# A change to a kernel

A Trainium2 kernel in raw Bass. Each change is traced through the code before it is run; then its result is given, and at the end why.

## The kernel

This version passes the check below. Parts that the changes do not touch are left out, as marked.

~~~python
from contextlib import ExitStack
import concourse.bass as bass
from concourse import mybir
F32 = mybir.dt.float32
F32R = mybir.dt.float32r
F16 = mybir.dt.float16
BF16 = mybir.dt.bfloat16
ALU = mybir.AluOpType
ACT = mybir.ActivationFunctionType
AX_X = mybir.AxisListType.X
P = 128
B, L, D = 4, 1024, 256
KD = D // P
F = 1024
KF = F // P
N = 512
NC = L // N
NS = 16
E = 8
# ... lines 20 to 22 left out
LIMIT = 7.0
ALPHA = 1.702
# ... lines 25 to 30 stand in the diff
    ("h_filter", 8), ("g_filter", 8), ("h_synth", 8), ("g_synth", 8), ("gamma", 2), ("beta", 2),
    ("w1_s", 8), ("w2_s", 8), ("h1_s", 8), ("h2_s", 8), ("w3_s", 2), ("ln1_g", 2), ("ln1_b", 2),
    ("bd", 2), ("A_log", 32), ("D", 2), ("ln2_g", 2), ("ln2_b", 2), ("b1", 8), ("b2", 2),
    ("norm_w", 2), ("bbc", 1),
):
    PACK[_name] = (_at, _at + _width)
# ... lines 37 to 48 stand in the diff
LAG = 2
LAG_DOWN = 5
# ... lines 51 to 58 left out
    def __init__(self, sem, layer, per, unit=1):
        self.sem, self.layer, self.per, self.unit = sem, layer, per, unit
# ... lines 61 to 66 left out
    def at(self, b, k):
        return (b + 1 + self.layer) * self.batch + k * self.unit
class Wave:
    def __init__(self, tag, place, at, y0, sqb, rsb, xr):
# ... lines 71 to 84 left out
        self.qt = buf("qt", 2048, [P, 2, D])
        self.vt = buf("vt", 2048, [P, 2, D])
# ... lines 87 to 94 left out
def build(nc, a):
    ctx = ExitStack()
    with ctx:
        def sb(name, shape, dt):
            return ctx.enter_context(nc.sbuf_tensor(name, shape, dt))
        w1 = sb("w1", [P, KD, F], F16)
# ... lines 101 to 109 stand in the diff
        gx = sb("gx", [P, KD, L], F32)
        x2 = sb("x2", [P, KD, L], F32)
        xb = sb("xb", [P, KD, L], BF16)
        so = sb("so", [P, KD, L], F32)
        pk = sb("pk", [P, PACKED], F32)
# ... lines 115 to 121 stand in the diff
        s_g1 = sb("s_g1", [P, KF], F32)
        s_g2 = sb("s_g2", [P, KF], F32)
        mbias16 = sb("mbias16", [P, E, 2, KD], BF16)
        mbias = sb("mbias", [P, E, 2, KD], F32)
# ... lines 126 to 137 stand in the diff
        first = sb("first", [P, NJ, E], F32)
        second = sb("second", [P, NJ, E], F32)
        gtmp = sb("gtmp", [P, NJ, E], F32)
        gm1 = sb("gm1", [P, NJ], F32)
        gm2 = sb("gm2", [P, NJ], F32)
        gix = sb("gix", [P, NJ], F32)
# ... lines 144 to 150 stand in the diff
            sb(name, [P, size // 4], F32)
            def place(name, at, shape, dt):
                return nc.alloc_sbuf_tensor_at(name, shape, dt, offset=base + at)
            return place
# ... lines 155 to 161 stand in the diff
        rs0 = r1("rs0", 49152, [P, N], F32)
        wave = Wave("", r1, 0, 43008, 33792, 18432, 38912)
        wave0 = Wave("_0", r2, 0, 34816, 43008, 31744, 0)
        gate = r1("gate", 0, [P, NB, N], F32)
# ... lines 166 to 172 stand in the diff
        xn1_0 = r1("xn1_0", 43008, [P, KD, N], F32)
# ... lines 174 to 180 stand in the diff
        zt = r2("zt", 43008, [P, KD, N], F32)
# ... lines 182 to 190 stand in the diff
        nrm = [r2("nrm_0", 6144, [P, KD, N], F32), r2("nrm_1", 0, [P, KD, N], F32)]
        hff = r2("hff", 10240, [P, 2, N], F32)
        wf1 = r2("wf1", 43008, [P, KD, F], F32)
        nf = r2("nf", 14336, [P, NC, KD, N], BF16)
        mw1 = r2("mw1", 18432, [P, E, KD, 2, D], BF16)
        mw2 = r2("mw2", 34816, [P, E, KD, D], BF16)
        def ps(name):
            return ctx.enter_context(nc.psum_tensor(name, [P, 2, N], F32))
        psy, psf = ps("psy"), ps("psf")
        psu = ctx.enter_context(nc.psum_tensor("psu", [P, 4, N], F32))
        psg, psb = psu[:, 0:2], psu[:, 2:4]
        def row_bank(n):
            return 2 - n % 2
        def input_banks(n):
            return psu[:, 1:3] if n % 2 == 0 else psu[:, 2:0:-1]
        def col(name, k=0, w=1):
            lo, hi = PACK[name]
            return pk[:, lo + k:lo + k + w]
# ... lines 209 to 212 left out
        xn1 = [xn1_0[:], chunk(so, 1)]
        hb = [psf[:, 1], psg[:, 0]]
        lin_bank = [(psf[:, 1], psf[:, 1]), (psy[:, 0], psy[:, 0])]
        lf_bank = [psy[:, 0], psf[:, 0]]
        def kv_bank(w):
            return psg[:, 0] if w is wave else psb[:, 0]
        def lb_bank(w):
            return psf[:, 1] if w is wave else psg[:, 1]
        def both(t):
            return t.rearrange("p (o n) -> p o n", o=1).broadcast_to([P, KD, t.shape[-1]])
        def last8(t):
            return t.rearrange("p (j o) -> p j o", o=1).broadcast_to([P, NJ, E])
# ... lines 225 to 227 left out
        def sig(name, per, unit=1):
            s = Signal(ctx.enter_context(nc.semaphore(name)), layer, per, unit)
            signals.append(s)
            return s
        def one(name):
            return ctx.enter_context(nc.semaphore(name))
        packs_in = one("packs_in")
        w12_in = one("w12_in")
        h1_in = one("h1_in")
        h2_in = one("h2_in")
        w3_in = one("w3_in")
        wl1_in = one("wl1_in")
        b2_in = one("b2_in")
        pool_const = one("pool_const")
# ... lines 242 to 247 stand in the diff
        li_sq = sig("li_sq", NC)
        li_var = sig("li_var", NC)
# ... lines 250 to 262 left out
        g1_hi = sig("g1_hi", NC * KF)
        g1_lo = sig("g1_lo", NC * KF)
        g2_mm = sig("g2_mm", NC * KF)
        g2_f = sig("g2_f", NC * KF)
        g2_hi = sig("g2_hi", NC * KF)
        g2_lo = sig("g2_lo", NC * KF)
        w3_mm = sig("w3_mm", NC * KF)
        signals = signals_late
        gate0 = sig("gate0", NC)
        conv = sig("conv", 88)
# ... lines 273 to 300 left out
        le_step = sig("le_step", LE_STEPS * NC)
# ... lines 302 to 340 left out
        gate_step = sig("gate_step", GATE_STEPS)
        gate_d = sig("gate_d", 1)
# ... lines 343 to 349 stand in the diff
        p1_mm = sig("p1_mm", Q)
# ... lines 351 to 364 left out
        arrived = one("arrived")
        released = {e: one(f"released_{e}") for e in ("pool", "act", "pe", "dve")}
# ... lines 367 to 377 left out
        def tasks(step):
            lo, hi = (ends[-1] * s / NS for s in (step, step + 1))
            return [task for task in range(3 * KF) if lo <= ends[task] < hi]
        def halves(step, late):
            lo, hi = (ends[-1] * s / (2 * NS) for s in (2 * step + late, 2 * step + late + 1))
# ... lines 383 to 386 left out
        def _(sp):
# ... lines 388 to 422 left out
            sp.dma_start(wbc[:], a["wbc"]).then_inc(wl1_in, 16)
# ... lines 424 to 456 left out
        def _(pool):
# ... lines 458 to 460 left out
            def const(ins):
                nonlocal k
                k += 1
                ins.then_inc(pool_const, 1)
                pool.wait_ge(pool_const, k)
            const(pool.memset(ident[:], 0.0))
            const(pool.affine_select(out=ident[:], in_=ident[:], compare_op=ALU.not_equal, fill=1.0,
                                     base=0, pattern=[[-1, P]], channel_multiplier=1))
            const(pool.memset(headmask[:], 1.0))
            hm = headmask[:].rearrange("p (h d) -> p h d", d=HEAD)
            const(pool.affine_select(out=hm, in_=hm, compare_op=ALU.is_ge, fill=0.0, base=0,
                                     pattern=[[-HEAD, P // HEAD], [0, HEAD]], channel_multiplier=1))
            const(pool.affine_select(out=hm, in_=hm, compare_op=ALU.is_ge, fill=0.0, base=HEAD - 1,
                                     pattern=[[HEAD, P // HEAD], [0, HEAD]], channel_multiplier=-1))
            for e in range(E):
                const(pool.memset(rank[:, :, e:e + 1], float(E - e)))
            const(pool.memset(comb[:], 0.0))
            assert k == POOL_CONST
            pool.wait_ge(x_in[0].sem, x_in[0].at(0, 1))
            pool.dma_start(h1w[:], a["h1"]).then_inc(h1_in, 16)
# ... lines 481 to 488 stand in the diff
            def ffn_task(b, c, task):
                kind, m = divmod(task, KF)
                k = c * KF + m
                if kind == 0:
                    pool.wait_ge(h_hi.sem, h_hi.at(b, k + 1))
                    pool.tensor_tensor(hp[:, 1, m], tf[:, m % 2], hp[:, 0, m], ALU.subtract)\
# ... lines 495 to 502 stand in the diff
                pool.wait_ge(y_acc.sem, y_acc.at(b, k))
                out = chunk(gx, c) if n < NS - 1 else chunk(so, c)
                pool.tensor_tensor(out, chunk(gx, c), sy[:, n % 2], ALU.add).then_inc(y_acc.sem, 1)
            def l0_out(b, c, w):
# ... lines 507 to 511 left out
                pool.tensor_tensor(chunk(gx, c), chunk(gx, c), w.xr[:], ALU.add).then_inc(x2n.sem, 1)
# ... lines 513 to 519 left out
            def expert_low(b, r):
                pool.wait_ge(ahi_done.sem, ahi_done.at(b, r + 1))
                pool.tensor_tensor(ap2[:, r % NB, 1], af[:, r % NB], ap2[:, r % NB, 0], ALU.subtract)\
                    .then_inc(alo_done.sem, 1)
            def expert_out(b, c, ahead):
# ... lines 525 to 530 left out
                pool.tensor_tensor(outc[:], outc[:], chunk(x2, c), ALU.add).then_inc(out_ready.sem, 1)
# ... lines 532 to 577 left out
        def _(act):
# ... lines 579 to 582 left out
            def split_input(b, c):
# ... lines 584 to 586 left out
                act.activation(xp[:, 0], xn_chunk(c), ACT.Copy).then_inc(li_hi.sem, 1)
            def l0_square(b, c):
                act.wait_ge(li_cen.sem, li_cen.at(b, c + 1))
                if c == 0:
                    act.wait_ge(le_step.sem, le_step.at(b - 1, LE_STEPS - 1))
# ... lines 592 to 595 left out
            def l0_std(b, c):
# ... lines 597 to 599 left out
                act.activation(rs0[:], rs0[:], ACT.Exp, scale=-0.5).then_inc(li_rstd.sem, 1)
            def ffn_task(b, c, task):
                kind, m = divmod(task, KF)
                k = c * KF + m
                if kind == 0:
# ... lines 605 to 612 left out
                    act.activation(sa[:, m % 2], bank[:, 0], ACT.Silu, scale=col("w1_s", m))\
                        .then_inc(silu_a.sem, 1)
                elif kind == 1:
# ... lines 616 to 620 left out
                    act.activation(tf[:, m % 2], psf[:, m % 2], ACT.Gelu, scale=s_g1[:, m:m + 1])\
                        .then_inc(g1_f.sem, 1)
                else:
# ... lines 624 to 626 left out
                    else:
                        act.wait_ge(g2_lo.sem, g2_lo.at(b, k - 1))
                    act.activation(tf[:, m % 2], psf[:, m % 2], ACT.Gelu, scale=s_g2[:, m:m + 1])\
                        .then_inc(g2_f.sem, 1)
            def ffn_high(b, c, task):
                kind, m = divmod(task, KF)
                k = c * KF + m
                if kind == 0:
# ... lines 635 to 637 left out
                    act.activation(hp[:, 0, m], tf[:, m % 2], ACT.Copy).then_inc(h_hi.sem, 1)
                elif kind == 1:
                    act.wait_ge(g1_f.sem, g1_f.at(b, k + 1))
                    if m == 0:
                        act.wait_ge(g2_mm.sem, g2_mm.at(b, c * KF))
                    act.activation(g1p[:, 0, m], tf[:, m % 2], ACT.Copy, scale=G_UP).then_inc(g1_hi.sem, 1)
# ... lines 644 to 656 stand in the diff
                act.activation(w.qe[:], w.qe[:], ACT.Exp).then_inc(q_exp.sem, 1)
            def turn_copy(b, w):
                pair = psf if w is wave else psg
                act.wait_ge(turned.sem, turned.at(b, 1))
                act.activation(w.qt[:], pair[:, 0].rearrange("p (j c) -> p j c", j=2), ACT.Copy)\
                    .then_inc(qt_done.sem, 1)
                act.activation(w.vt[:], pair[:, 1].rearrange("p (j c) -> p j c", j=2), ACT.Copy)\
# ... lines 664 to 668 left out
            def lb_root(b, c, w):
# ... lines 670 to 673 left out
                act.activation(w.rsb[:], w.rsb[:], ACT.Exp, scale=-0.5).then_inc(lb_rstd.sem, 1)
            def head_copy(b, c):
                act.wait_ge(x2n.sem, x2n.at(b, c + 1))
                act.wait_ge(out_ready.sem, out_ready.at(b - 1, c + 1))
                act.activation(chunk(x2, c), chunk(gx, c), ACT.Copy).then_inc(le_copy.sem, 1)
# ... lines 679 to 685 left out
            def head_root(b, c):
                act.wait_ge(le_var.sem, le_var.at(b, c + 1))
                act.activation(v1[:], hb[c], ACT.Ln, bias=eps[:]).then_inc(le_ln.sem, 1)
                act.wait_ge(le_ln.sem, le_ln.at(b, 2 * c + 1))
                act.activation(delta[c][:, 0], v1[:], ACT.Exp, scale=-0.5)
                act.activation(v1[:], v1[:], ACT.Exp, scale=-1.0).then_inc(le_rstd.sem, 1)
            def head_root1(b, c):
                act.wait_ge(le_step.sem, le_step.at(b, LE_STEPS * c + 1))
                act.activation(delta[c][:, 1], v1[:], ACT.Ln, bias=eps[:]).then_inc(le_ln.sem, 1)
                act.wait_ge(le_ln.sem, le_ln.at(b, 2 * c + 2))
                act.activation(delta[c][:, 1], delta[c][:, 1], ACT.Exp, scale=-0.5).then_inc(le_rstd1.sem, 1)
            def head_b16(b, c):
                act.wait_ge(le_step.sem, le_step.at(b, LE_STEPS * c + 2))
                act.wait_ge(moe_s.sem, moe_s.at(b - 1, c + 1))
                act.activation(chunk(xb, c), xc[c], ACT.Copy).then_inc(le_xb.sem, 1)
            def softplus(b, c):
                act.wait_ge(z_done.sem, z_done.at(b, KD * (c + 1)))
                act.activation(delta[c][:], zt[:], ACT.Abs).then_inc(z_abs.sem, 1)
                act.wait_ge(z_abs.sem, z_abs.at(b, c + 1))
                act.activation(delta[c][:], delta[c][:], ACT.Exp, scale=-1.0).then_inc(z_exp.sem, 1)
                act.wait_ge(z_exp.sem, z_exp.at(b, c + 1))
                act.activation(delta[c][:], delta[c][:], ACT.Ln, bias=1.0).then_inc(z_ln.sem, 1)
# ... lines 708 to 717 left out
            def carry_state(b, n):
                act.wait_ge(scan_done.sem, scan_done.at(b, KD * (n + 1)))
                act.activation(carry[:, :, n:n + 1], st[:, n % 2, :, N - 1:N], ACT.Copy).then_inc(carried.sem, 1)
# ... lines 721 to 729 left out
            def lf_root(b, c):
# ... lines 731 to 734 left out
                act.activation(rs3[:], rs3[:], ACT.Exp, scale=-0.5).then_inc(lf_rstd.sem, 1)
# ... lines 736 to 750 left out
            def expert_root(b, c):
                act.wait_ge(m_ms.sem, m_ms.at(b, c + 1))
                act.wait_ge(m_step.sem, m_step.at(b, c))
                act.activation(rsm[:], psg[:, 1], ACT.Ln, bias=eps[:]).then_inc(m_ln.sem, 1)
                act.wait_ge(m_ln.sem, m_ln.at(b, c + 1))
                act.activation(rsm[:], rsm[:], ACT.Exp, scale=-0.5).then_inc(m_rms.sem, 1)
# ... lines 757 to 763 left out
            def expert_high(b, r):
# ... lines 765 to 767 left out
                act.activation(ap2[:, r % NB, 0], af[:, r % NB], ACT.Copy).then_inc(ahi_done.sem, 1)
# ... lines 769 to 887 left out
            act.wait_ge(dve_const, DVE_CONST)
# ... lines 889 to 900 left out
        def _(pe):
# ... lines 902 to 905 left out
            def l0_mean(b, c):
                pe.wait_ge(x_in[c].sem, x_in[c].at(b, 1))
                if c == 0:
                    pe.wait_ge(le_step.sem, le_step.at(b - 1, LE_PARTS))
# ... lines 910 to 968 left out
            def project(b, c, m):
                k = c * KF + m
                pe.wait_ge(g2_hi.sem, g2_hi.at(b, k + 1))
                pe.wait_ge(g2_lo.sem, g2_lo.at(b, k + 1))
# ... lines 973 to 1017 left out
            def head_mean(b, c):
# ... lines 1019 to 1023 left out
                average(hb[c], chunk(gx, c)).then_inc(le_mean.sem, 1)
            def head_var(b, c):
                pe.wait_ge(le_sq.sem, le_sq.at(b, c + 1))
                average(hb[c], sq1).then_inc(le_var.sem, 1)
            def head_delta(b, c, t):
                if t == 0:
                    pe.wait_ge(le_step.sem, le_step.at(b, LE_STEPS * c + HEAD_STEPS))
                else:
                    pe.wait_ge(z_done.sem, z_done.at(b, c * KD + t))
                for k in range(KD):
                    last = pe.matmul(hb[c], wd[:, k, t * P:(t + 1) * P], xn1[c][:, k],
# ... lines 1035 to 1038 left out
            def head_delta1(b, c):
                head_delta(b, c, 1)
# ... lines 1041 to 1047 stand in the diff
                if n == 0:
                    pe.wait_ge(head_done.sem, head_done.at(b, c + 1))
                if k == 0:
# ... lines 1051 to 1063 stand in the diff
                if c == 0:
                    pe.wait_ge(head_done.sem, head_done.at(b, NC))
# ... lines 1066 to 1087 left out
            def hidden2(b, c, m):
# ... lines 1089 to 1093 left out
                for t in range(KD):
                    last = pe.matmul(psb[:, t], wf2[:, m, t * P:(t + 1) * P], hff[:, m % 2],
                                     start=(m == 0), stop=(m == KF - 1))
                last.then_inc(f2_mm.sem, 1)
            def expert_mean(b, c):
# ... lines 1099 to 1101 left out
                average(psg[:, 1], sqm).then_inc(m_ms.sem, 1)
            def expert_logits(b):
                pe.wait_ge(m_ln.sem, m_ln.at(b, NC))
                pe.wait_ge(nf_done.sem, nf_done.at(b, NC))
                for j in range(NJ):
                    out = psg[:, 1, j * E:(j + 1) * E]
# ... lines 1108 to 1110 left out
                    last = pe.matmul(out, ones16[:], gbias[:], start=False, stop=True)
                last.then_inc(gate_mm.sem, 1)
# ... lines 1113 to 1121 stand in the diff
                    pe.wait_ge(cs_done.sem, cs_done.at(b, NC))
                    pe.wait_ge(y_done.sem, y_done.at(ahead, 1))
# ... lines 1124 to 1130 stand in the diff
                e, t = divmod(q, KD)
                bank = psy if r % 2 == 0 else psg
                if r == 0:
                    pe.wait_ge(mw_in.sem, mw_in.at(b, 2))
# ... lines 1135 to 1141 stand in the diff
                    for kk in range(KD):
                        last = pe.matmul(bank[:, half], mw1[:, e, kk, half, t * P:(t + 1) * P], nf[:, c, kk],
                                         start=(kk == 0), stop=(kk == KD - 1))
                last.then_inc(p1_mm.sem, 1)
            def expert_down(b, r):
                c, q = divmod(r, NQ)
                e, t = divmod(q, KD)
                if q == 0:
# ... lines 1150 to 1153 left out
                    for h in range(KD):
                        pe.matmul(psb[:, h], b2s[:, h * P:(h + 1) * P], cs[:, c], start=True, stop=False)
                pe.wait_ge(alo_done.sem, alo_done.at(b, r + 1))
                for h in range(KD):
                    for part in range(2):
                        last = pe.matmul(psb[:, h], mw2[:, e, t, h * P:(h + 1) * P], ap2[:, r % NB, part],
                                         start=False, stop=(q == NQ - 1 and part == 1))
# ... lines 1161 to 1185 left out
            def batch(b0, b1, last=False):
# ... lines 1187 to 1239 left out
                if b1 is not None:
                    expert_spread(b1, 0, ahead)
                    for r in range(Q + LAG_DOWN):
# ... lines 1243 to 1246 left out
                        if r % KD == KD - 1 and 1 <= r // KD < NC * E:
# ... lines 1248 to 1261 left out
            pe.wait_ge(dve_const, DVE_CONST)
            pe.wait_ge(pool_const, POOL_CONST)
            l0_mean(0, 0)
            l0_var(0, 0)
# ... lines 1266 to 1272 stand in the diff
                next_turn(pe, "pe")
            batch(0, -1, last=True)
# ... lines 1275 to 1277 left out
        def _(dve):
            k = 0
            def const(ins):
# ... lines 1281 to 1294 stand in the diff
                f = pk[:, lo:hi].rearrange("p (t k) -> p t k", k=4)
                const(dve.tensor_copy(synth[:, j, :, 0:1], f[:, :, 0:1]))
                const(dve.tensor_tensor(synth[:, j, :, 1:2], f[:, :, 1:2], f[:, :, 2:3], ALU.add))
                const(dve.tensor_copy(synth[:, j, :, 2:3], f[:, :, 3:4]))
                const(dve.tensor_tensor(synth[:, j, :, 3:4], f[:, :, 0:1], f[:, :, 1:2], ALU.add))
                const(dve.tensor_tensor(synth[:, j, :, 4:5], f[:, :, 2:3], f[:, :, 3:4], ALU.add))
# ... lines 1301 to 1306 stand in the diff
            const(dve.tensor_scalar(lin_lo[:], blin, -1.0, -LIMIT, ALU.mult, ALU.add))
            const(dve.tensor_scalar(lin_hi[:], blin, -1.0, LIMIT, ALU.mult, ALU.add))
            const(dve.tensor_scalar(lin_one[:], blin, 1.0, None, ALU.add))
            dve.wait_ge(act_const, 1)
            const(dve.tensor_scalar(aneg[:], aneg[:], -1.0, None, ALU.mult))
            dve.wait_ge(dve_const, k)
            assert k == DVE_CONST
            def l0_center(b, c):
                dve.wait_ge(li_mean.sem, li_mean.at(b, c + 1))
                dve.tensor_tensor(xn_chunk(c), xn_chunk(c), both(lin_bank[c][0]), ALU.subtract)\
# ... lines 1317 to 1320 left out
            def ffn_task(b, c, task):
                kind, m = divmod(task, KF)
                k = c * KF + m
                if kind == 0:
                    bank = psf if m % 2 == 0 else psy
# ... lines 1326 to 1328 left out
                    elif c >= 1:
                        dve.wait_ge(g2_lo.sem, g2_lo.at(b, c * KF))
                    else:
                        dve.wait_ge(x2n.sem, x2n.at(b - 1, NC))
                    dve.scalar_tensor_tensor(tf[:, m % 2], bank[:, 1], s_h[:, m:m + 1], sa[:, m % 2],
                                             ALU.mult, ALU.mult).then_inc(h_f.sem, 1)
                elif kind == 1:
                    dve.wait_ge(g1_hi.sem, g1_hi.at(b, k + 1))
                    dve.scalar_tensor_tensor(g1p[:, 1, m], tf[:, m % 2], G_UP, g1p[:, 0, m],
                                             ALU.mult, ALU.subtract).then_inc(g1_lo.sem, 1)
            def wavelets_and_attention(b, b1, w, beside=None):
                n = 0
                def step(ins):
                    nonlocal n
                    n += 1
                    ins.then_inc(conv.sem, 1)
                    if beside is not None:
                        beside(n)
# ... lines 1347 to 1393 left out
                dve.scalar_tensor_tensor(w.q0[:], w.l2[:], 0.0, w.qe[:], ALU.max, ALU.add).then_inc(q_done.sem, 1)
# ... lines 1395 to 1435 left out
                if b1 is not None:
                    dve.wait_ge(cs_done.sem, cs_done.at(b1, NC))
# ... lines 1438 to 1446 left out
            def lb_scale(b, c, w):
# ... lines 1448 to 1450 left out
                for t in range(KD):
                    part = w.y0[:, t, c * N:(c + 1) * N]
                    dve.tensor_scalar(part, part, col("gamma", t), col("beta", t), ALU.mult, ALU.add)\
                        .then_inc(lb_step.sem, 1)
            def head_center(b, c):
# ... lines 1456 to 1458 left out
                dve.tensor_tensor(xc[c], chunk(gx, c), both(hb[c]), ALU.subtract).then_inc(le_cen.sem, 1)
            def head_step(b, c, at, ins):
                ins.then_inc(le_step.sem, 1)
                dve.wait_ge(le_step.sem, le_step.at(b, LE_STEPS * c + at))
            def head_norm(b, c):
                dve.wait_ge(le_rstd.sem, le_rstd.at(b, c + 1))
                head_step(b, c, 1, dve.tensor_tensor(v1[:], hb[c], v1[:], ALU.mult))
                head_step(b, c, 2, dve.tensor_tensor(xc[c], xc[c], both(delta[c][:, 0]), ALU.mult))
            def head_norm1(b, c):
# ... lines 1468 to 1470 left out
                head_step(b, c, 3, dve.tensor_tensor(xn1[c], xc[c], both(delta[c][:, 1]), ALU.mult))
                for t in range(KD):
                    last = dve.tensor_scalar(xn1[c][:, t], xn1[c][:, t], col("ln1_g", t), col("ln1_b", t),
                                             ALU.mult, ALU.add)
                head_step(b, c, HEAD_STEPS, last)
            def head_z(b, c, t):
                dve.wait_ge(dt_mm.sem, dt_mm.at(b, c * KD + t + 1))
                dve.tensor_scalar(zt[:, t], hb[c], col("bd", t), None, ALU.add).then_inc(z_done.sem, 1)
            def head_z0(b, c):
                head_z(b, c, 0)
            def head_z1(b, c):
# ... lines 1482 to 1494 stand in the diff
                dve.wait_ge(le_copy.sem, le_copy.at(b, c + 1))
                for t in range(KD):
                    last = dve.scalar_tensor_tensor(gx[:, t, c * N:(c + 1) * N], xn1[c][:, t], col("D", t),
                                                    xc[c][:, t], ALU.mult, ALU.add)
                head_step(b, c, LE_STEPS, last)
                dve.tensor_tensor(chunk(so, c), delta[c][:], xn1[c], ALU.mult).then_inc(head_done.sem, 1)
            def state_input(b, c, n):
                k = c * NS + n
                dve.wait_ge(b_mm.sem, b_mm.at(b, k + 1))
                dve.tensor_tensor(input_banks(n), chunk(so, c), both(psu[:, row_bank(n)]), ALU.mult)\
                    .then_inc(u_done.sem, 1)
            def state_scan(b, c, n):
# ... lines 1507 to 1514 left out
                for t in range(KD):
                    dve.tensor_tensor_scan(st[:, n % 2, t], da[:, n % 4, t], banks[:, t],
                                           0.0 if c == 0 else carry[:, t, n:n + 1],
                                           ALU.mult, ALU.add).then_inc(scan_done.sem, 1)
            def state_output(b, c, n):
# ... lines 1520 to 1524 left out
                dve.tensor_tensor(sy[:, n % 2], st[:, n % 2], both(psb[:, 1]), ALU.mult).then_inc(cy_done.sem, 1)
# ... lines 1526 to 1541 left out
            def block_out(b, c):
                dve.wait_ge(f2_mm.sem, f2_mm.at(b, (c + 1) * KF))
                for t in range(KD):
                    part = so[:, t, c * N:(c + 1) * N]
                    last = dve.scalar_tensor_tensor(part, psb[:, t], col("b2", t), part, ALU.add, ALU.add)
                last.then_inc(block_done.sem, 1)
            def expert_norm(b, c):
# ... lines 1549 to 1552 left out
                for t in range(KD):
                    last = dve.tensor_scalar(nf[:, c, t], xrms[:, t], col("norm_w", t), None, ALU.mult)
                last.then_inc(nf_done.sem, 1)
            def expert_gate(b):
                at = 0
                def step(ins):
                    nonlocal at
                    at += 1
                    ins.then_inc(gate_step.sem, 1)
                    dve.wait_ge(gate_step.sem, gate_step.at(b, at))
                dve.wait_ge(gate_mm.sem, gate_mm.at(b, 1))
                step(dve.tensor_copy(lg16[:], psg[:, 1, 0:NJ * E].rearrange("p (j e) -> p j e", e=E)))
                step(dve.tensor_copy(lg[:], lg16[:]))
                for largest, chosen in ((gm1, first), (gm2, second)):
                    step(dve.tensor_reduce(largest[:], lg[:], AX_X, ALU.max))
                    step(dve.tensor_tensor(gtmp[:], lg[:], last8(largest[:]), ALU.is_equal))
                    step(dve.tensor_tensor(gtmp[:], gtmp[:], rank[:], ALU.mult))
                    step(dve.tensor_reduce(gix[:], gtmp[:], AX_X, ALU.max))
                    step(dve.tensor_tensor(chosen[:], gtmp[:], last8(gix[:]), ALU.is_equal))
                    if chosen is first:
                        step(dve.scalar_tensor_tensor(lg[:], first[:], -3e38, lg[:], ALU.mult, ALU.add))
                dve.tensor_tensor(gex[:], gm2[:], gm1[:], ALU.subtract).then_inc(gate_d.sem, 1)
                dve.wait_ge(gate_e.sem, gate_e.at(b, 1))
                step(dve.tensor_scalar(gw1[:], gex[:], 1.0, None, ALU.add))
                step(dve.reciprocal(gw1[:], gw1[:]))
                step(dve.tensor_scalar(gw1[:], gw1[:], A_UP, None, ALU.mult))
                step(dve.tensor_tensor(gw2[:], gex[:], gw1[:], ALU.mult))
# ... lines 1580 to 1597 stand in the diff
                dve.wait_ge(p1_mm.sem, p1_mm.at(b, r + 1))
                if r >= NB:
                    dve.wait_ge(af_done.sem, af_done.at(b, r - NB + 1))
                dve.tensor_scalar(gate[:, r % NB], bank[:, 0], mbias[:, e, 0, t:t + 1], LIMIT,
                                  ALU.add, ALU.min).then_inc(gmin_done.sem, 1)
                dve.tensor_scalar(lin[:, r % NB], bank[:, 1], lin_lo[:, e, t:t + 1], lin_hi[:, e, t:t + 1],
                                  ALU.max, ALU.min).then_inc(lin_done.sem, 1)
            def expert_scale(b, r):
# ... lines 1606 to 1608 left out
                dve.scalar_tensor_tensor(lin[:, r % NB], lin[:, r % NB], lin_one[:, e, t:t + 1],
                                         psf[:, 0], ALU.add, ALU.mult).then_inc(scaled.sem, 1)
            def expert_sum(b, c):
                dve.wait_ge(p2_mm.sem, p2_mm.at(b, (c + 1) * NQ))
                dve.wait_ge(moe_g.sem, moe_g.at(b, c))
                dve.tensor_scalar(sum16[:], psb, 1.0 / A_UP, None, ALU.mult).then_inc(moe_r.sem, 1)
                dve.wait_ge(moe_r.sem, moe_r.at(b, c + 1))
                dve.tensor_tensor(sum16[:], chunk(xb, c), sum16[:], ALU.add).then_inc(moe_s.sem, 1)
# ... lines 1617 to 1721 left out
_NAMES = ("x", "pack", "w1", "w2", "h1", "h2", "w3", "wd", "wbc", "wf1", "wf2", "mlp1_w", "mlp1_b", "mlp2_w",
          "mlp2_b", "gate_w", "gate_b")
def kernel(**inputs):
    import numpy as _np
# ... lines 1726 to 1728 left out
    g = {k: _np.asarray(v) for k, v in inputs.items()}
# ... lines 1730 to 1732 left out
    def stationary(w):
        return w.T.reshape(-1, P, w.shape[0]).transpose(1, 0, 2)
    vectors = {
# ... lines 1736 to 1739 left out
        "h2_s": g["L0_ffn_h2_s"], "w3_s": g["L0_ffn_w3_s"], "ln1_g": g["L1_attn_ln1_g"],
        "ln1_b": g["L1_attn_ln1_b"], "bd": g["L1_attn_bd"], "A_log": g["L1_attn_A_log"],
        "D": g["L1_attn_D"], "ln2_g": g["L1_attn_ln2_g"], "ln2_b": g["L1_attn_ln2_b"],
        "b1": g["L1_attn_b1"], "b2": g["L1_attn_b2"], "norm_w": g["L1_ffn_norm_weight"],
        "bbc": _np.concatenate([g["L1_attn_bbc"]] * (P // 32)),
    }
    wbc = g["L1_attn_Wbc"]
    mlp1 = g["L1_ffn_mlp1_weight"].reshape(E, D, 2, KD, P)
    mlp2 = g["L1_ffn_mlp2_weight"].reshape(E, D, KD, P)
    arrays = {
        "x": g["L0_attn_x"].reshape(B, L, KD, P).transpose(0, 3, 2, 1),
        "pack": _np.concatenate([columns(vectors[k]) for k in PACK], axis=1),
# ... lines 1752 to 1758 stand in the diff
        "mlp2_w": mlp2.transpose(3, 0, 2, 1),
        "mlp2_b": g["L1_ffn_mlp2_bias"],
        "gate_w": g["L1_ffn_gate_weight"].reshape(E, KD, P).transpose(2, 1, 0),
        "gate_b": g["L1_ffn_gate_bias"].reshape(1, E),
# ... lines 1763 to 1765 left out
    for name in _NAMES:
        v = _np.ascontiguousarray(arrays[name])
# ... lines 1768 to 1773 left out
    return out.transpose(0, 3, 2, 1).reshape(B, L, D)
~~~

## The check

Each version is built for the chip and then run in the instruction-level simulator with its race detector on. The run must end, and the outputs must be finite and agree with the reference within bounds. A version can fail by a data race, a semaphore race, a deadlock, NaN or inf, wrong values, a read of memory that it has not written, or a refusal by the build. The simulator fills memory that was never written with NaN and refuses most reads of bytes that still belong to an earlier tile. The race detector takes semaphore waits and drains, with what follows from them, as order. Queue order serves between TensorE's matmuls and transposes, except in the row-tile case below; on another engine it does not order a compute instruction's write after an earlier compute instruction's read, whatever the distance. It also counts as data races, when nothing orders them, two engines on one PSUM bank and 32-partition quadrant, reads included; two matmuls from different row tiles of one tiling mode into one bank and quadrant; and two Pool instructions in which different Q7 cores both read or both write the same 16 partitions, the cores being counted from each operand's start partition. A wait on an engine's compute instruction covers its earlier compute instructions. Most reads of SBUF or PSUM bytes last written under another tensor's name are refused, padding included.

## Change 1, to the kernel above

~~~diff
--- before.py
+++ after.py
@@ -25,6 +25,7 @@
 H_UP = 128.0
 G_UP = 4.0
 A_UP = 1024.0
+F_UP = 8.0
 PACK = {}
 _at = 0
 for _name, _width in (
@@ -37,12 +38,12 @@
     _at += _width
 PACKED = _at
 POOL_CONST = 14
-DVE_CONST = 24
+DVE_CONST = 25
 LB_STEPS = 3
-LE_STEPS = 9
+LE_STEPS = 11
 HEAD_STEPS = 4
 LE_PARTS = HEAD_STEPS + 1
-GATE_STEPS = 21
+GATE_STEPS = 20
 NJ = L // P
 NQ = E * KD
 NB = 3
@@ -101,9 +102,9 @@
         w2 = sb("w2", [P, KD, F], F16)
         h1w = sb("h1w", [P, KF, F], F16)
         h2w = sb("h2w", [P, KF, F], F16)
-        w3 = sb("w3", [P, KF, D], F32R)
+        w3 = sb("w3", [P, KF, D], F16)
         wd = sb("wd", [P, KD, D], F32)
-        wbc = sb("wbc", [P, KD, 64], F32)
+        wbc = sb("wbc", [P, KD, P], F32)
         wf2 = sb("wf2", [P, KF, D], F32)
         xn = sb("xn", [P, KD, L + 2], F32)
         xp = sb("xp", [P, 2, KD, N], F16)
@@ -115,7 +116,7 @@
         ident = sb("ident", [P, P], F32)
         meanw = sb("meanw", [P, P], F32)
         headmask = sb("headmask", [P, P], F32)
-        sel = sb("sel", [64, 32], F32R)
+        sel = sb("sel", [P, 32], BF16)
         synth = sb("synth", [P, 2, KD, 5], F32)
         aneg = sb("aneg", [P, KD, NS], F32)
         s_h = sb("s_h", [P, KF], F32)
@@ -126,12 +127,13 @@
         lin_lo = sb("lin_lo", [P, E, KD], F32)
         lin_hi = sb("lin_hi", [P, E, KD], F32)
         lin_one = sb("lin_one", [P, E, KD], F32)
-        b2s = sb("b2s", [64, D], F32R)
+        b2s = sb("b2s", [P, D], BF16)
         wgate = sb("wgate", [P, KD, E], BF16)
         gbias = sb("gbias", [1, E], BF16)
         ones16 = sb("ones16", [1, P], BF16)
         rank = sb("rank", [P, NJ, E], F32)
         eps = sb("eps", [P, 1], F32)
+        rest = sb("rest", [P, 32], F32)
         carry = sb("carry", [P, KD, NS], F32)
         lg16 = sb("lg16", [P, NJ, E], BF16)
         lg = sb("lg", [P, NJ, E], F32)
@@ -144,7 +146,8 @@
         gex = sb("gex", [P, NJ], F32)
         gw1 = sb("gw1", [P, NJ], F32)
         gw2 = sb("gw2", [P, NJ], F32)
-        comb = sb("comb", [P, NJ, 64], F32)
+        comb = sb("comb", [P, NJ, 32], F32)
+        s_w3 = sb("s_w3", [P, KD], F32)
         R1, R2 = 51200, 51200
         def region(name, size):
             base = -(-nc.sbuf_base // 32) * 32
@@ -155,7 +158,7 @@
         r1, r2 = region("region1", R1), region("region2", R2)
         hp = r1("hp", 0, [P, 2, KF, N], F16)
         g1p = r1("g1p", 16384, [P, 2, KF, N], F16)
-        g2p = r1("g2p", 32768, [P, 2, 2, N], F32R)
+        g2p = r1("g2p", 32768, [P, 2, 2, N], F16)
         sa = r1("sa", 40960, [P, 2, N], F32)
         tf = r1("tf", 45056, [P, 2, N], F32)
         sq0_1 = r1("sq0_1", 40960, [P, KD, N], F32)
@@ -166,7 +169,7 @@
         lin = r1("lin", 6144, [P, NB, N], F32)
         sum16 = r1("sum16", 20480, [P, KD, N], BF16)
         gate1 = r1("gate1", 33792, [P, KD, N], F32)
-        cs = r1("cs", 23424, [64, NC, N], F32R)
+        cs = r1("cs", 23424, [P, NC, N], BF16)
         af = r1("af", 12288, [P, NB, N], F32)
         ap2 = r1("ap2", 27520, [P, NB, 2, N], F16)
         outc = r1("outc", 38912, [P, KD, N], F32)
@@ -174,7 +177,7 @@
         sqm = r1("sqm", 40960, [P, KD, N], F32)
         rsm = r1("rsm", 45056, [P, N], F32)
         xrms = r1("xrms", 47104, [P, KD, N], F32)
-        ct = r1("ct", 45056, [64, N], F32)
+        ct = r1("ct", 45056, [P, N], F32)
         sq2 = r1("sq2", 40960, [P, KD, N], F32)
         rs3 = r1("rs3", 49152, [P, N], F32)
         xc_0 = r2("xc_0", 10240, [P, KD, N], F32)
@@ -182,9 +185,9 @@
         sq1 = r2("sq1", 43008, [P, KD, N], F32)
         sq0_0 = r2("sq0_0", 43008, [P, KD, N], F32)
         v1 = r2("v1", 47104, [P, N], F32)
-        bcf = r2("bcf", 47104, [64, N], F32)
+        bcf = r2("bcf", 47104, [P, N], F32)
         delta = [r2("delta_0", 6144, [P, KD, N], F32), r2("delta_1", 0, [P, KD, N], F32)]
-        bcs = [r2("bcs_0", 49152, [64, N], F32R), r2("bcs_1", 4096, [64, N], F32R)]
+        bcs = [r2("bcs_0", 49152, [P, N], BF16), r2("bcs_1", 4096, [P, N], BF16)]
         da = r2("da", 10240, [P, 4, KD, N], F32)
         st = r2("st", 26624, [P, 2, KD, N], F32)
         sy = r2("sy", 34816, [P, 2, KD, N], F32)
@@ -242,6 +245,7 @@
         dve_const = one("dve_const")
         act_const = one("act_const")
         b2s_zero = one("b2s_zero")
+        dve_sel = one("dve_sel")
         x_in = [sig(f"x_in{c}", 1, 16) for c in range(NC)]
         li_mean = sig("li_mean", NC)
         li_cen = sig("li_cen", NC)
@@ -343,7 +347,7 @@
         gate_e = sig("gate_e", 1)
         comb_done = sig("comb_done", 1)
         comb_t = sig("comb_t", NC)
-        ct_done = sig("ct_done", 2 * NC)
+        ct_done = sig("ct_done", 4 * NC)
         cs_done = sig("cs_done", NC)
         cb_mm = sig("cb_mm", NC * E)
         Q = NC * NQ
@@ -481,8 +485,8 @@
             pool.dma_start(w3[:], a["w3"]).then_inc(w3_in, 16)
             pool.dma_start(h2w[:], a["h2"]).then_inc(h2_in, 16)
             pool.wait_ge(b2s_zero, 1)
-            pool.dma_start(b2s[E:2 * E, :], a["mlp2_b"]).then_inc(b2_in, 16)
-            pool.dma_start(b2s[32 + E:32 + 2 * E, :], a["mlp2_b"]).then_inc(b2_in, 16)
+            for part in (0, 64, 96):
+                pool.dma_start(b2s[part + E:part + 2 * E, :], a["mlp2_b"]).then_inc(b2_in, 16)
             def l0_low(b, c):
                 pool.wait_ge(li_hi.sem, li_hi.at(b, c + 1))
                 pool.tensor_tensor(xp[:, 1], xn_chunk(c), xp[:, 0], ALU.subtract).then_inc(li_lo.sem, 1)
@@ -495,8 +499,8 @@
                         .then_inc(h_lo.sem, 1)
                 elif kind == 2:
                     pool.wait_ge(g2_hi.sem, g2_hi.at(b, k + 1))
-                    pool.tensor_tensor(g2p[:, m % 2, 1], tf[:, m % 2], g2p[:, m % 2, 0].bitcast(F32),
-                                       ALU.subtract).then_inc(g2_lo.sem, 1)
+                    pool.scalar_tensor_tensor(g2p[:, m % 2, 1], tf[:, m % 2], F_UP, g2p[:, m % 2, 0],
+                                              ALU.mult, ALU.subtract).then_inc(g2_lo.sem, 1)
             def state_add(b, c, n):
                 k = c * NS + n
                 pool.wait_ge(cy_done.sem, cy_done.at(b, k + 1))
@@ -644,13 +648,13 @@
                 else:
                     act.wait_ge(g2_f.sem, g2_f.at(b, k + 1))
                     act.wait_ge(w3_mm.sem, w3_mm.at(b, k - 1))
-                    act.activation(g2p[:, m % 2, 0], tf[:, m % 2], ACT.Copy).then_inc(g2_hi.sem, 1)
+                    act.activation(g2p[:, m % 2, 0], tf[:, m % 2], ACT.Copy, scale=F_UP).then_inc(g2_hi.sem, 1)
             def l0_gate(b, c):
                 act.wait_ge(w3_mm.sem, w3_mm.at(b, (c + 1) * KF))
                 act.wait_ge(y_acc.sem, y_acc.at(b - 1, (c + 1) * NS))
                 for t in range(KD):
                     last = act.activation(gx[:, t, c * N:(c + 1) * N], psy[:, t], ACT.Silu,
-                                          scale=col("w3_s", t))
+                                          scale=s_w3[:, t:t + 1])
                 last.then_inc(gate0.sem, 1)
             def q_expo(b, w):
                 act.wait_ge(q_min.sem, q_min.at(b, 1))
@@ -1041,7 +1045,7 @@
             def head_bc(b, c):
                 pe.wait_ge(z_done.sem, z_done.at(b, (c + 1) * KD))
                 for k in range(KD):
-                    last = pe.matmul(hb[c][0:64], wbc[:, k], xn1[c][:, k], start=(k == 0), stop=(k == KD - 1))
+                    last = pe.matmul(hb[c], wbc[:, k], xn1[c][:, k], start=(k == 0), stop=(k == KD - 1))
                 last.then_inc(bc_mm.sem, 1)
             def spread_b(b, c, n):
                 k = c * NS + n
@@ -1051,13 +1055,13 @@
                     pe.wait_ge(moe_r.sem, moe_r.at(b - 1, NC))
                 else:
                     pe.wait_ge(scan_done.sem, scan_done.at(b, KD * (k - 1) + 1))
-                pe.matmul(psu[:, row_bank(n)], sel[:, n:n + 1].broadcast_to([64, P]), bcs[c][:],
+                pe.matmul(psu[:, row_bank(n)], sel[:, n:n + 1].broadcast_to([P, P]), bcs[c][:],
                           start=True, stop=True).then_inc(b_mm.sem, 1)
             def spread_c(b, c, n):
                 k = c * NS + n
                 if k >= 1:
                     pe.wait_ge(cy_done.sem, cy_done.at(b, k))
-                pe.matmul(psb[:, 1], sel[:, NS + n:NS + n + 1].broadcast_to([64, P]), bcs[c][:],
+                pe.matmul(psb[:, 1], sel[:, NS + n:NS + n + 1].broadcast_to([P, P]), bcs[c][:],
                           start=True, stop=True).then_inc(c_mm.sem, 1)
             def lf_average(b, c, beside):
                 pe.wait_ge(y_acc.sem, y_acc.at(b, (c + 1) * NS))
@@ -1113,9 +1117,10 @@
             def expert_turn(b, c):
                 pe.wait_ge(comb_done.sem, comb_done.at(b, 1))
                 if c >= 1:
-                    pe.wait_ge(ct_done.sem, ct_done.at(b, 2 * c - 1))
+                    pe.wait_ge(ct_done.sem, ct_done.at(b, 4 * c - 3))
                 for j in range(N // P):
-                    last = pe.transpose(psg[0:64, 1, j * P:(j + 1) * P], comb[:, c * N // P + j], ident[:])
+                    four = comb[:, c * N // P + j].rearrange("p (o e) -> p o e", o=1).broadcast_to([P, 4, 32])
+                    last = pe.matmul(psg[:, 1, j * P:(j + 1) * P], four, ident[:], start=True, stop=True)
                 last.then_inc(comb_t.sem, 1)
             def expert_spread(b, k, ahead):
                 if k == 0:
@@ -1124,7 +1129,7 @@
                 else:
                     pe.wait_ge(scaled.sem, scaled.at(b, k * KD))
                 c, e = divmod(k, E)
-                pe.matmul(psf[:, 0], sel[:, e:e + 1].broadcast_to([64, P]), cs[:, c],
+                pe.matmul(psf[:, 0], sel[:, e:e + 1].broadcast_to([P, P]), cs[:, c],
                           start=True, stop=True).then_inc(cb_mm.sem, 1)
             def expert_up(b, r, ahead):
                 c, q = divmod(r, NQ)
@@ -1135,7 +1140,7 @@
                     pe.wait_ge(f1_done.sem, f1_done.at(b, NC * KF))
                 elif r == 1:
                     pe.wait_ge(kv_masked.sem, kv_masked.at(ahead, 1))
-                    pe.wait_ge(ct_done.sem, ct_done.at(b, 2 * NC))
+                    pe.wait_ge(ct_done.sem, ct_done.at(b, 4 * NC))
                 else:
                     pe.wait_ge(lin_done.sem, lin_done.at(b, r - 1))
                 for half in range(2):
@@ -1266,7 +1271,7 @@
             opening()
             pe.wait_ge(wl1_in, 48)
             pe.wait_ge(packs_in, 64)
-            pe.wait_ge(b2_in, 32)
+            pe.wait_ge(b2_in, 48)
             next_turn(pe, "pe")
             with pe.Fori(0, B - 2):
                 batch(0, -1)
@@ -1281,14 +1286,16 @@
                 nonlocal k
                 k += 1
                 ins.then_inc(dve_const, 1)
-            dve.memset(b2s[:].bitcast(F32), 0.0).then_inc(b2s_zero, 1)
+            dve.memset(b2s[:], 0.0).then_inc(b2s_zero, 1)
             const(dve.memset(meanw[:], 1.0 / D))
             const(dve.memset(eps[:], LN_EPS))
             const(dve.memset(ones16[:], 1.0))
             for side in (0, L + 1):
                 const(dve.memset(xn[:, :, side:side + 1], 0.0))
             dve.wait_ge(pool_const, POOL_CONST)
-            const(dve.tensor_tensor(sel[:], ident[0:64, 0:32], ident[0:64, 32:64], ALU.add))
+            dve.tensor_tensor(rest[:], ident[:, 0:32], ident[:, 64:96], ALU.add).then_inc(dve_sel, 1)
+            dve.wait_ge(dve_sel, 1)
+            const(dve.tensor_tensor(sel[:], rest[:], ident[:, 96:128], ALU.add))
             dve.wait_ge(packs_in, 64)
             for j, name in enumerate(("h_synth", "g_synth")):
                 lo, hi = PACK[name]
@@ -1301,6 +1308,7 @@
             const(dve.tensor_scalar(s_h[:], col("w2_s", 0, KF), H_UP, None, ALU.mult))
             const(dve.tensor_scalar(s_g1[:], col("h1_s", 0, KF), 1.0 / H_UP, None, ALU.mult))
             const(dve.tensor_scalar(s_g2[:], col("h2_s", 0, KF), 1.0 / G_UP, None, ALU.mult))
+            const(dve.tensor_scalar(s_w3[:], col("w3_s", 0, KD), 1.0 / F_UP, None, ALU.mult))
             const(dve.tensor_copy(mbias[:], mbias16[:]))
             dve.wait_ge(dve_const, k)
             blin = mbias[:, :, 1]
@@ -1482,13 +1490,14 @@
                 head_z(b, c, 1)
             def head_parts(b, c):
                 dve.wait_ge(bc_mm.sem, bc_mm.at(b, c + 1))
-                head_step(b, c, LE_PARTS, dve.tensor_scalar(bcf[:], hb[c][0:64], col("bbc")[0:64], None, ALU.add))
+                head_step(b, c, LE_PARTS, dve.tensor_scalar(bcf[:], hb[c], col("bbc"), None, ALU.add))
                 head_step(b, c, 6, dve.tensor_copy(bcs[c][:], bcf[:]))
-                head_step(b, c, 7, dve.tensor_tensor(bcs[c][32:64], bcf[32:64], bcs[c][32:64].bitcast(F32),
-                                                     ALU.subtract))
+                head_step(b, c, 7, dve.tensor_tensor(bcf[64:P], bcf[64:P], bcs[c][64:P], ALU.subtract))
+                head_step(b, c, 8, dve.tensor_copy(bcs[c][64:P], bcf[64:P]))
+                head_step(b, c, 9, dve.tensor_tensor(bcs[c][96:P], bcf[96:P], bcs[c][96:P], ALU.subtract))
             def head_softplus(b, c):
                 dve.wait_ge(z_ln.sem, z_ln.at(b, c + 1))
-                head_step(b, c, 8, dve.scalar_tensor_tensor(delta[c][:], zt[:], 0.0, delta[c][:],
+                head_step(b, c, 10, dve.scalar_tensor_tensor(delta[c][:], zt[:], 0.0, delta[c][:],
                                                             ALU.max, ALU.add))
             def head_late(b, c):
                 dve.wait_ge(le_xb.sem, le_xb.at(b, c + 1))
@@ -1580,18 +1589,21 @@
                 step(dve.tensor_tensor(first[:], first[:], last8(gw1[:]), ALU.mult))
                 step(dve.tensor_tensor(second[:], second[:], last8(gw2[:]), ALU.mult))
                 step(dve.tensor_tensor(comb[:, :, E:2 * E], first[:], second[:], ALU.add))
-                step(dve.tensor_scalar(comb[:, :, 0:E], comb[:, :, E:2 * E], 1.0 / ALPHA, None, ALU.mult))
                 assert at == GATE_STEPS
-                dve.tensor_copy(comb[:, :, 32:32 + 2 * E], comb[:, :, 0:2 * E]).then_inc(comb_done.sem, 1)
+                dve.tensor_scalar(comb[:, :, 0:E], comb[:, :, E:2 * E], 1.0 / ALPHA, None, ALU.mult)\
+                    .then_inc(comb_done.sem, 1)
             def expert_parts(b, c):
                 dve.wait_ge(comb_t.sem, comb_t.at(b, c + 1))
                 dve.wait_ge(cs_done.sem, cs_done.at(b, c))
-                dve.tensor_copy(ct[:], psg[0:64, 1]).then_inc(ct_done.sem, 1)
-                dve.wait_ge(ct_done.sem, ct_done.at(b, 2 * c + 1))
+                dve.tensor_copy(ct[:], psg[:, 1]).then_inc(ct_done.sem, 1)
+                dve.wait_ge(ct_done.sem, ct_done.at(b, 4 * c + 1))
                 dve.tensor_copy(cs[:, c], ct[:]).then_inc(ct_done.sem, 1)
-                dve.wait_ge(ct_done.sem, ct_done.at(b, 2 * c + 2))
-                dve.tensor_tensor(cs[32:64, c], ct[32:64], cs[32:64, c].bitcast(F32), ALU.subtract)\
-                    .then_inc(cs_done.sem, 1)
+                dve.wait_ge(ct_done.sem, ct_done.at(b, 4 * c + 2))
+                dve.tensor_tensor(ct[64:P], ct[64:P], cs[64:P, c], ALU.subtract).then_inc(ct_done.sem, 1)
+                dve.wait_ge(ct_done.sem, ct_done.at(b, 4 * c + 3))
+                dve.tensor_copy(cs[64:P, c], ct[64:P]).then_inc(ct_done.sem, 1)
+                dve.wait_ge(ct_done.sem, ct_done.at(b, 4 * c + 4))
+                dve.tensor_tensor(cs[96:P, c], ct[96:P], cs[96:P, c], ALU.subtract).then_inc(cs_done.sem, 1)
             def expert_clip(b, r):
                 e, t = divmod(r % NQ, KD)
                 bank = psy if r % 2 == 0 else psg
@@ -1752,7 +1764,7 @@
         "w1": stationary(g["L0_ffn_w1_w"]), "w2": stationary(g["L0_ffn_w2_w"]),
         "h1": stationary(g["L0_ffn_h1_w"]), "h2": stationary(g["L0_ffn_h2_w"]),
         "w3": stationary(g["L0_ffn_w3_w"]), "wd": stationary(g["L1_attn_Wd"]),
-        "wbc": stationary(_np.concatenate([wbc, wbc])),
+        "wbc": stationary(_np.concatenate([wbc] * (P // 32))),
         "wf1": stationary(g["L1_attn_W1"]), "wf2": stationary(g["L1_attn_W2"]),
         "mlp1_w": mlp1.transpose(4, 0, 3, 2, 1),
         "mlp1_b": g["L1_ffn_mlp1_bias"].reshape(E, KD, P, 2).transpose(2, 0, 3, 1),
~~~

### Trace

1. Inventory, in the diff's order.
- Constants: `F_UP = 8.0`, `DVE_CONST` 24→25, `LE_STEPS` 9→11, `GATE_STEPS` 21→20.
- SBUF: `w3` becomes F16, `wbc` is [P,KD,P], `sel` is [P,32] BF16, `b2s` is [P,D] BF16, `rest` and `s_w3` are new, and `comb` narrows to 32.
- Regions: `g2p` F16, `cs` BF16 on 128 partitions, `ct` and `bcf` on 128, `bcs` BF16 on 128.
- Semaphores: `dve_sel` is new, `ct_done` goes to 4·NC per batch, and `b2_in` now ends at 48.
- Pool: three `b2s` DMAs, and `scalar_tensor_tensor` for the low part of g2.
- ACT: copy with `scale=F_UP`, and gate scale `s_w3`.
- PE: `head_bc` on 128 rows, K=128 spreads, and `expert_turn` as a matmul into all of `psg[:,1]`.
- DVE: `sel` built in two adds, `s_w3`, five `head_parts` steps, a new gate tail, and five instructions in `expert_parts`.
- Host: `wbc` repeated four times.

2. Does the space hold? `w3` falls 8192→4096 bytes, `comb` 2048→1024, `b2s` 1024→512 and `sel` 128→64. `wbc` grows 512→1024 and `rest` adds 128; `s_w3` adds 8 before padding. The net is a clear shrink. In region1, `cs` takes 2·512·2 = 2048 bytes from 23424 to 25472, below `ap2` at 27520. `g2p` takes 4096 bytes, 32768 to 36864. In region2, `bcs_0` ends at 50176, under 51200, and `bcs_1` ends at 5120, under `delta_0` at 6144.

3. DVE constants. The first `rest` add increments `dve_sel`, not `dve_const`, and `sel` remains one `const`. Only `s_w3` adds a count: 24+1 = 25, so `assert k == DVE_CONST` holds. `rest` is written and read on one queue; `dve.wait_ge(dve_sel, 1)` stands between. `ident` is ready through `pool_const` 14. `s_w3` reads `col("w3_s", 0, KD)` after `packs_in` 64, and ACT passes `act.wait_ge(dve_const, DVE_CONST)` at its start.

4. What does `sel` select? Row k, column n is 1 for k = n, 64+n and 96+n. Rows 32 to 63 get zero. The moving operand must therefore hold parts that sum to the value in groups 0, 2 and 3, and something finite in group 1.

5. `head_parts`, c = 0.
- Step 5 writes `bcf` on 128 rows.
- Step 6 writes `bcs` = bf16(x) everywhere.
- Step 7 makes `bcf[64:P]` = x − hi.
- Step 8 copies that to `bcs[64:P]`, the middle part.
- Step 9 makes `bcs[96:P]` = (x − hi) − mid.

Groups 0, 2, 3 hold hi, mid, low, and group 1 holds hi, finite and weighted zero. The three bf16 parts carry about 24 bits. Each step goes through `head_step`, which waits on its own count, so every in-place rewrite is ordered. The starts, 64 with 64 rows and 96 with 32, match between both inputs, so the different-quadrant hang rule for two SBUF inputs is not met.

6. Step numbers. `head_softplus` is 10 and `head_late` is `LE_STEPS` = 11. For c = 1 they are 21 and 22, equal to the signal's 22 per batch. `l0_square` waits at(b−1, LE_STEPS−1) = 10, again the softplus of chunk 0, as 8 of 9 was. `l0_mean` waits `LE_PARTS` = 5, the PSUM read of chunk 0. The printed literals 1 and 2 are unmoved; waits in omitted lines cannot be seen.

7. Does `spread_b` read a finished `bcs`? It waits `head_done` at c+1, which DVE raises after steps 5 to 11.

8. `head_bc` now touches quadrants 2 and 3 of `hb[c]`. The preceding `head_delta` already wrote all 128 partitions, and `z_done` at (c+1)·KD follows DVE's read of them. The reader `head_parts` waits `bc_mm`. Host side, four copies of 32 rows give 128 columns, hence [128,2,128], the new `wbc`. The packed `bbc` was already repeated P//32 times, so rows 64 to 127 carry a real bias.

9. Gate count: 2 casts, 5+1 for the first choice, 5 for the second make 13. Then three on `gw1`, `gw2`, `first`, `second` and the comb add make 20. The assert agrees. The final `comb[:, :, 0:E]` write reads columns written by step 20, which is waited. Its `comb_done` completes both halves. Columns 16 to 31 are zero from Pool's memset.

10. `expert_turn`: `four` is [P,4,32], 128 stationary columns with a zero step; against `ident` the output is comb transposed four times down the partitions, [128,128] per j. Four j's fill 512 columns, one bank. Each uses `start=True`; clearing bits elsewhere in the bank harms nothing, because no group continues and only bits are cleared, not data (the Trainium skill's PSUM page). Both operands are F32. A 3-D stationary pattern is new in the printed lines, though stepped broadcasts already serve as stationary operands.

11. `ct_done`, NC = 2. For c = 0 the counts are 1 to 4, then `cs_done` 1. For c = 1, `expert_turn` waits 4·1−3 = 1, DVE's read of `psg[:,1]`. DVE then waits `comb_t` 2 and `cs_done` 1 before rewriting `ct`, and produces 5 to 8. `expert_up` r = 1 waits 8, while the PSUM read was count 5. No foreign wait lies between 5 and 8, so no cycle is added. Waits 4c+1 to 4c+4 sit before each dependent operation, including the reuse of `ct[64:P]` after the copy that read it.

12. `ct` at 45056 overlays `rsm`, already 128 rows wide. DVE's reads of `rsm` finish through `nf_done`, `expert_logits`, `gate_mm`, then DVE. The wider `ct` is therefore ordered.

13. `b2s`: DVE zeroes all rows and raises `b2s_zero`. Pool then fills rows 8–15, 72–79 and 104–111. Three DMAs give 48, which PE awaits in full. These rows meet hi, mid and low of the combine weights without the `1.0 / ALPHA` factor. Group 1 of `b2s` is zero, so hi is not counted twice. The declared dtype of `mlp2_b` is left out; Pool DMAs may cast in any case.

14. g2: hi = f16(8·tf), lo = 8·tf − hi, and `s_w3` divides by 8 inside Silu. The scale cancels once, in `l0_gate`. `w3` F16 is filled by a Pool DMA, which may cast. Its sibling weights with `_s` scales are F16 too, so fp16 holding is plausible. The matmul lines are left out, but both operands change together. `tf` reuse still waits `g2_lo`.

15. Is `pool.scalar_tensor_tensor` accepted? All operands are SBUF with an immediate scalar. The Trainium skill does not say that this form is confined to VectorE, and no printed Pool line uses it. This stays a residual build risk.

16. Weighing: counts, splits, waits and widths all agree. The riskiest new access is the in-place reuse of `ct[64:P]` and `cs[64:P]`, closed by `dve.wait_ge(ct_done.sem, ct_done.at(b, 4 * c + 2))` and its two successors. What remains is builder acceptance of the Pool operation and the 3-D stationary pattern. The forecast is a pass.

Verdict before the run: it passes the check (chance of passing: 82 in 100).

### Result

The version was refused by the build.

~~~text
ValueError: I-785: Engine Pool is invalid for TensorScalarPtr instruction. Must be DVE. A scalar_tensor_tensor runs only on the Vector engine (DVE), and the compiler refuses the program. Use nc.vector.scalar_tensor_tensor
  line 460, in build: @block.gpsimd
  line 573, in _: opening()
  line 542, in opening: ffn_task(0, c, task)
  line 502, in ffn_task: pool.scalar_tensor_tensor(g2p[:, m % 2, 1], tf[:, m % 2], F_UP, g2p[:, m % 2, 0],
~~~

## Trying a fix

Step 15 named this open risk: message line 502 is Pool's `scalar_tensor_tensor` for `g2_lo`, reached through 542 and 573. It needs `F_UP` times `tf` minus the high half. ACT can scale `tf` in place, ordered by a new signal, so Pool keeps its accepted `tensor_tensor` subtract; DVE lacks kind 2.

~~~diff
--- before.py
+++ after.py
@@ -269,4 +269,5 @@
         g2_mm = sig("g2_mm", NC * KF)
         g2_f = sig("g2_f", NC * KF)
+        g2_up = sig("g2_up", NC * KF)
         g2_hi = sig("g2_hi", NC * KF)
         g2_lo = sig("g2_lo", NC * KF)
@@ -500,6 +501,6 @@
                 elif kind == 2:
                     pool.wait_ge(g2_hi.sem, g2_hi.at(b, k + 1))
-                    pool.scalar_tensor_tensor(g2p[:, m % 2, 1], tf[:, m % 2], F_UP, g2p[:, m % 2, 0],
-                                              ALU.mult, ALU.subtract).then_inc(g2_lo.sem, 1)
+                    pool.tensor_tensor(g2p[:, m % 2, 1], tf[:, m % 2], g2p[:, m % 2, 0],
+                                       ALU.subtract).then_inc(g2_lo.sem, 1)
             def state_add(b, c, n):
                 k = c * NS + n
@@ -649,5 +650,7 @@
                     act.wait_ge(g2_f.sem, g2_f.at(b, k + 1))
                     act.wait_ge(w3_mm.sem, w3_mm.at(b, k - 1))
-                    act.activation(g2p[:, m % 2, 0], tf[:, m % 2], ACT.Copy, scale=F_UP).then_inc(g2_hi.sem, 1)
+                    act.activation(tf[:, m % 2], tf[:, m % 2], ACT.Copy, scale=F_UP).then_inc(g2_up.sem, 1)
+                    act.wait_ge(g2_up.sem, g2_up.at(b, k + 1))
+                    act.activation(g2p[:, m % 2, 0], tf[:, m % 2], ACT.Copy).then_inc(g2_hi.sem, 1)
             def l0_gate(b, c):
                 act.wait_ge(w3_mm.sem, w3_mm.at(b, (c + 1) * KF))
~~~

Pool again issues only a `tensor_tensor`. Both halves come from `tf` times 8, an exact scaling, and `s_w3` still cancels it. `g2_f` orders the in-place write after the Gelu, `g2_up` orders the high copy, and `g2_hi` covers both for Pool. The new signal rises once per task, 16 per batch. The main doubts are its left-out reset and a fault hidden so far, such as the 3-D stationary pattern in `expert_turn`. Chance of passing: 74 in 100.

The patched version was refused by the build.

~~~text
AssertionError: matmul: the stationary operand (lhsT) lowers to [[256, 128], [0, 4], [1, 32]], which must be a [K, M] pattern with exactly one free dimension (got 3 dims including the partition dim); slice or rearrange lhsT so its free dims merge (the compiler back end: "RHS AP can only have one free dimension")
  line 907, in build: @block.tensor
  line 1280, in _: batch(0, -1)
  line 1241, in batch: expert_turn(b1, 0)
  line 1126, in expert_turn: last = pe.matmul(psg[:, 1, j * P:(j + 1) * P], four, ident[:], start=True, stop=True)
~~~

### A second try, on top of the first

The Pool refusal is gone; tracing went on into the PE block, where a fault it had hidden shows. Message line 1126 is `expert_turn`'s `pe.matmul`, reached through 1241 and 1280. `four` lowers to [256, 128], [0, 4], [1, 32]: 8·32 elements per row, then four repeats of 32 columns. A zero step beside a unit step cannot merge, and a stationary operand may have one free dimension. Change 1 set this off by narrowing `comb` to 32 and repeating it in the pattern. The repair can store the four copies, 128 adjacent columns per block. DVE already made one copy before the change, so three copies and `pe.transpose` suit; Pool's memset still zeroes the gaps. The `sel` broadcasts have one free dimension and need no change.

~~~diff
--- before.py
+++ after.py
@@ -44,5 +44,5 @@
 HEAD_STEPS = 4
 LE_PARTS = HEAD_STEPS + 1
-GATE_STEPS = 20
+GATE_STEPS = 21
 NJ = L // P
 NQ = E * KD
@@ -147,5 +147,5 @@
         gw1 = sb("gw1", [P, NJ], F32)
         gw2 = sb("gw2", [P, NJ], F32)
-        comb = sb("comb", [P, NJ, 32], F32)
+        comb = sb("comb", [P, NJ, P], F32)
         s_w3 = sb("s_w3", [P, KD], F32)
         R1, R2 = 51200, 51200
@@ -1123,6 +1123,5 @@
                     pe.wait_ge(ct_done.sem, ct_done.at(b, 4 * c - 3))
                 for j in range(N // P):
-                    four = comb[:, c * N // P + j].rearrange("p (o e) -> p o e", o=1).broadcast_to([P, 4, 32])
-                    last = pe.matmul(psg[:, 1, j * P:(j + 1) * P], four, ident[:], start=True, stop=True)
+                    last = pe.transpose(psg[:, 1, j * P:(j + 1) * P], comb[:, c * N // P + j], ident[:])
                 last.then_inc(comb_t.sem, 1)
             def expert_spread(b, k, ahead):
@@ -1593,7 +1592,9 @@
                 step(dve.tensor_tensor(second[:], second[:], last8(gw2[:]), ALU.mult))
                 step(dve.tensor_tensor(comb[:, :, E:2 * E], first[:], second[:], ALU.add))
+                step(dve.tensor_scalar(comb[:, :, 0:E], comb[:, :, E:2 * E], 1.0 / ALPHA, None, ALU.mult))
                 assert at == GATE_STEPS
-                dve.tensor_scalar(comb[:, :, 0:E], comb[:, :, E:2 * E], 1.0 / ALPHA, None, ALU.mult)\
-                    .then_inc(comb_done.sem, 1)
+                for part in (32, 64, 96):
+                    last = dve.tensor_copy(comb[:, :, part:part + 2 * E], comb[:, :, 0:2 * E])
+                last.then_inc(comb_done.sem, 1)
             def expert_parts(b, c):
                 dve.wait_ge(comb_t.sem, comb_t.at(b, c + 1))
~~~

The stationary operand is now 128 adjacent columns. Gate steps are 20 plus the scale, 21, each waited, and `comb_done` on the last copy covers the other two. `comb` takes 4096 bytes, 2048 above the original, while `w3` gave back 4096, so space should hold. Order between batches is as for the former single copy. The DVE block and the whole simulated run are still untried, so a race or value fault could remain. Chance of passing: 77 in 100.

The patched version passed the check.

The run confirms that both refusals are gone and that the whole program, `g2_up` and the DVE tail included, passes the check; it was not run on a chip. The patch cures both faults. It keeps `F_UP` but gives up the narrow `comb` and the 20-step gate count, and adds an ACT instruction and a wait per kind 2 task. Neither try's hunks were shown passing alone.

## Why change 1 failed

Two rules of the builder decide the case, and both come from its messages: `scalar_tensor_tensor` is accepted on DVE only, and a stationary operand may have one free dimension. The first concerns the engine, so SBUF operands and an immediate scalar do not help. The second concerns the lowered pattern, so a legal zero step does not help where it stands beside a unit step.

Before the change, Pool took the low part with a plain `tensor_tensor`, since the high part was unscaled. `comb` was 64 columns wide, and its columns 32 to 47 were a copy that DVE had stored, so `pe.transpose` read adjacent columns.

On a chip. The build refuses this version, so no program exists and nothing reaches a chip.

The trace in hindsight. Step 15 went wrong in its weighing. It reached the right line, noted that "no printed Pool line uses it", and still filed the matter as "a residual build risk". The printed code gave a usable sign. Every other `scalar_tensor_tensor` in the printed lines is issued by `dve`, for example the closely matching `g1p[:, 1, m]` line in DVE's kind 1. That pattern suggests the limit but does not prove it; knowledge of the builder's engine rule would have decided it.

Step 10 met the second fault and reasoned past it. It named the 3-D stationary pattern as new, then took comfort that "stepped broadcasts already serve as stationary operands". Those are `sel` columns, a single zero-step dimension of 128; `four` has a zero step over 4 and a unit step over 32, which do not merge. The first refusal hid this one, and the first try's forecast listed it as a doubt without mending it.

Step 16 named both as open and still forecast a pass. The recounts in steps 2, 3, 6, 9 and 11 hold for the version as changed. In the patched version the gate has 21 steps again and `comb` is 128 columns wide.

To carry over. When a change gives an engine an instruction form it did not issue before, check that this engine accepts that form, apart from operands and memory. In particular, `scalar_tensor_tensor` on Pool is refused even with SBUF operands and an immediate scalar; scaling in place on ACT, a wait and a Pool `tensor_tensor` were accepted. Likewise reduce each new stationary operand to its lowered pattern: a repeat of a block of columns has two free dimensions and is refused, while a repeat of one column has one. A build refusal can hide the next, so settle every open acceptance question before a try.
